# A change to a kernel

A Trainium2 kernel in raw Bass. Each change is traced through the code before it is run; then its result is given, and at the end why.

## The inputs

From the reference program:

~~~python
kernel_name = 'mk_adaln_d1_jaxref_r8_5e3a0b'
~~~

The reference program's inputs, by name, type and shape:

~~~text
L0_attn_x: float32 [4, 1024, 128]
L0_attn_W_q: float32 [128, 128]
L0_attn_W_k: float32 [128, 128]
L0_attn_W_v: float32 [128, 128]
L0_attn_W_o: float32 [128, 128]
L0_ffn_sg: float32 [352, 128]
L0_ffn_su: float32 [352, 128]
L0_ffn_sd: float32 [128, 352]
L0_ffn_rg: float32 [7, 352, 128]
L0_ffn_ru: float32 [7, 352, 128]
L0_ffn_rd: float32 [7, 128, 352]
L0_ffn_wr: float32 [7, 128]
L0_ffn_rb: float32 [7]
L0_c: float32 [4, 128]
L0_wmod: float32 [128, 768]
~~~

## The kernel

This version passes the check below. Parts that the changes do not touch are left out, as marked.

~~~python
from contextlib import ExitStack
import numpy as np
import concourse.bass as bass
from concourse import mybir
F32 = mybir.dt.float32
BF16 = mybir.dt.bfloat16
I32 = mybir.dt.int32
F32R = mybir.dt.float32r
ALU = mybir.AluOpType
ACT = mybir.ActivationFunctionType
AX = mybir.AxisListType
B, S, D = 4, 1024, 128
NH, DK = 16, 8
HQ = 4
NG = NH // HQ
NQ = B * NG
T = 128
TB = S // T
NT = B * TB
CH = 512
NP = 3
RUNS = ((0, NP), (0, 2), (0, 1))
KR = sum(b - a for a, b in RUNS) * DK
HG = 64
KS = HG - NP
HC = HQ // 2
VW = 32
NE, NI = 7, 352
EX = NE + 1
IC = [(0, 128), (128, 128), (256, 96)]
EPS = 1e-5
SCALE = float(DK) ** -0.5
LOW = -3.0e38
CG = CH // T
DW = CH // 2
KW = S + DW
TOP = 2
GRP = 2
GB = B // GRP
GT = NT // GRP
GC = GB * S // CH
NC = GRP * GC
STG = (TOP * GB * S + NE * (T - 1)) // T
ST = GRP * STG
RW = D + 2 * NE
SB = 4
SU = 3 * SB
CST, _at = {}, 0
for _name, _w in (("before", T), ("ones", T), ("steps", GT), ("tiles", STG), ("token", NT), ("pad", RW), ("spare", ST)):
# ... lines 50 to 57 stand in the diff
    [(3, 0, CH, True)],
    [(4, CH, T, True), (6, CH, 3 * T, True)],
    [(7, CH, CH, True)],
# ... lines 61 to 70 stand in the diff
    return [tuple(sorted(rows[k:k + 2])) for k in range(0, len(rows), 2)]
def whole_pieces(j, paired):
    masked = [("masked", 2 * j + g, tuple((q, k0, w) for q, k0, w, _ in bank))
              for bank in HEAD_BANKS if bank[0][3] for g in range(2)]
    return masked + [("plain", 2 * j + g, ((q, 0, CH),)) for q in range(CG, TB) if q not in paired for g in range(2)]
def left_pieces(j, paired):
    return [("left", 2 * j + g, rows) for rows in halves(paired) for g in range(2)]
def early_pieces(j, paired):
    inner, units, out = whole_pieces(j, paired), halves(paired), []
    for t, rows in enumerate(units):
        part = inner[len(inner) * t // len(units):len(inner) * (t + 1) // len(units)]
        out += [("diff", 2 * j + g, rows) for g in range(2)] + part[:2]
        out += [("left", 2 * j + g, rows) for g in range(2)] + part[2:]
    return out
def piece_cost(kind, what):
    return len(what) * (DW + 75) if kind == "left" else sum(w + 70 for _, _, w in what)
def quad_pieces(n):
    near = [(n + 1,) + x for x in left_pieces(0, PAIRED[0]) + whole_pieces(1, PAIRED[1]) + left_pieces(1, PAIRED[1])]
# ... lines 89 to 110 stand in the diff
        for u in units[1:]:
            order += [("turn", u), ("project", u - 1)]
        order.append(("project", units[-1]))
        first = 3 * SLOTS if n == NQ - 2 else 2
        plan += [(first + k * (NS * SLOTS - first - 2) // len(order), kind, n, None, u)
# ... lines 116 to 122 stand in the diff
        out += [e for e in plan if e[0] == x]
    return out
def first_pieces():
    out = [(None, kind, 0, h, what) for j in range(HC) for kind, h, what in early_pieces(j, range(CG, TB))]
    out.append((None, "shift", 0, None, None))
    early = early_pieces(0, PAIRED[0])
    return out + [(None, kind, 1, h, what) for kind, h, what in early if kind != "left"]
RING_PIECES, RING_AT = [], {}
for _n, _pieces in [("first", first_pieces())] + [(n, quad_pieces(n)) for n in range(NQ)] + [("last", [(None, "norm", NQ - 1, None, 1)])]:
    RING_AT[_n] = range(len(RING_PIECES), len(RING_PIECES) + len(_pieces))
    RING_PIECES += _pieces
RING_INDEX = {e[1:]: x for x, e in enumerate(RING_PIECES)}
BY_ACT = {kind: [x for x, e in enumerate(RING_PIECES) if e[1] == kind] for kind in ("shift", "diff")}
BY_DVE = [x for x, e in enumerate(RING_PIECES) if e[1] not in BY_ACT]
TAKEN = {x: t for which in (BY_DVE, *BY_ACT.values()) for t, x in enumerate(which)}
LEFT_OF = {(e[2], e[3], q): x for x, e in enumerate(RING_PIECES) if e[1] == "left" for q in e[4]}
ABOVE = [[(RING_PIECES[x][2], RING_PIECES[x][3], q) for q in RING_PIECES[x][4]] for x in BY_ACT["diff"]]
ABOVE += [[(n + ahead, 2 * j + g, q) for g in range(2)] for n in range(NQ) for _, (ahead, j, q) in sorted(DIFF_AT.items()) if n + ahead < NQ]
ABOVE_AT = {key: t for t, keys in enumerate(ABOVE) for key in keys}
SHIFT_STEP = {RING_PIECES[x][2]: RING_PIECES[x][0] // SLOTS for x in BY_ACT["shift"] if RING_PIECES[x][0] is not None}
LAST_MAX = {n: max(x for x, e in enumerate(RING_PIECES) if e[2] == n and e[3] is not None) for n in range(NQ)}
FIRST_MAX = {n: min(x for x, e in enumerate(RING_PIECES) if e[2] == n and e[3] is not None) for n in range(NQ)}
def adaln_block(nc, x_d, wq_d, wk_d, wv_d, wo_d, sw_g_d, sw_u_d, sw_d_d, wr_d, rb_d, c_d, wmod_d,
                cos_d, sin_d, eye_d, tri_d, cst_d, ones_d, out_d):
    qs_d = nc.dram_tensor("q_parts_scratch", [NQ, NP, DK * HQ, S], BF16, kind="Internal").ap()
    ks_d = nc.dram_tensor("k_parts_scratch", [NQ, NP, DK * HQ, KW], BF16, kind="Internal").ap()
    slot_d = nc.dram_tensor("slot_rows_scratch", [ST * T, RW], F32, kind="Internal").ap()
    y_d = nc.dram_tensor("routed_results_scratch", [TOP * B * S + ST * T, D], F32, kind="Internal").ap()
    ctx = ExitStack()
    with ctx:
# ... lines 153 to 182 left out
        oT = sb("oT", [D, 2, CH])
        wr = sb("wr", [D, NE])
        hT = sb("hT", [D, 2, CH])
        att = ExitStack()
        v_all = sb("v_all", [T, NQ, TB, HQ * DK], at=att)
        qa, ka = [None] * 3, [None] * 3
        for m in (1, 2, 0):
            qa[m] = sb(f"qa{m}", [128, HC * S], BF16, at=att)
            ka[m] = sb(f"ka{m}", [128, HC * KW], BF16, at=att)
        above = sb("above", [T, HQ, TB - CG, DW], at=att)
        kd = sb("kd", [128, 2, DW], at=att)
        sb("spare", [T, 12 * CH - T - HQ * (TB - CG) * DW - 2 * DW - 3 * HC * DW // 2], at=att)
        v4 = [sb(f"v4_{m}", [T, TB, HQ, VW], at=att) for m in range(3)]
        tri = sb("tri", [T, CH], at=att)
        rowmax = [sb(f"rowmax{m}", [T, HQ, TB], at=att) for m in range(3)]
        leftmax = [sb(f"leftmax{m}", [T, HQ, TB - CG], at=att) for m in range(3)]
        mparts = [sb(f"mparts{m}", [HQ * TB, NP, T], BF16, at=att) for m in range(3)]
        mrest = sb("mrest", [HQ * TB, T], at=att)
        mneg = sb("mneg", [HQ * TB, T], at=att)
        junk = sb("junk", [T, RING, CH], at=att)
        outT = sb("outT", [128, 2, CH], at=att)
        recip = sb("recip", [T, CG, HQ], at=att)
# ... lines 205 to 212 left out
        cos = sb("cos", [128, S], at=pre)
        sin = sb("sin", [128, S], at=pre)
        rot = sb("rot", [128, 2, 2, 2, CH], at=pre)
        qk_parts = sb("qk_parts", [128, 2, 2, NP, KW], BF16, at=pre)
        pre.close()
        probs = [sb(f"probs{m}", [T, HQ, CH], at=att) for m in range(4)]
# ... lines 219 to 221 left out
        wds = sb("wds", [128, len(IC), D], at=att)
        wds_gated = sb("wds_gated", [128, B, len(IC), D], at=att)
# ... lines 224 to 232 left out
        wd = sb("wd", [128, NE, len(IC), D], at=moe)
# ... lines 234 to 250 left out
        slot = sb("slot", [T, TOP, NT], I32, at=moe)
# ... lines 252 to 257 left out
        sgs = sb("sgs", [128, 3, CH], at=shared_only)
        hid = sb("hid", [128, 2, len(IC), CH], at=shared_only)
# ... lines 260 to 264 left out
        hidT = sb("hidT", [128, 2, len(IC), T], at=moe)
        y_s = sb("y_s", [T, SB, D], at=moe)
        ps = ctx.enter_context(nc.psum_tensor("ps", [128, 8, CH], F32))
# ... lines 268 to 291 left out
        s_seen_act, s_seen_pool, s_seen_dve = sem("s_seen_act"), sem("s_seen_pool"), sem("s_seen_dve")
# ... lines 293 to 305 left out
        s_qk_in = [sem(f"s_qk_in{m}") for m in range(3)]
# ... lines 307 to 320 left out
        s_scores = sem("s_scores")
        s_exp = sem("s_exp")
        s_mask = sem("s_mask")
        s_pv = sem("s_pv")
# ... lines 325 to 387 left out
        def quad(i, r):
            return 3 * i + r
# ... lines 390 to 395 left out
        def ring_taken(eng, x):
            if x >= 0:
                eng.wait_ge({"shift": s_shift_free, "diff": s_above}.get(RING_PIECES[x][1], s_ring_free), TAKEN[x] + 1)
# ... lines 399 to 405 left out
        def tile(i, r, lag):
            t = SU * i + (r - lag)
            if isinstance(t, int) and not 0 <= t < ST:
# ... lines 409 to 412 left out
        GROUPED = 7
# ... lines 414 to 417 left out
        def needs(eng, semaphore, value):
            if not (isinstance(value, int) and value <= 0):
                eng.wait_ge(semaphore, value)
        @block.sync
        def _(sp):
# ... lines 423 to 429 left out
            for m in range(3):
                for g in range(2):
                    sp.dma_start(ka[m][g * HG + KR:(g + 1) * HG, :], ones_d.bitcast(BF16)).then_inc(s_ones, 16)
                    sp.dma_start(qa[m][g * HG + KR:g * HG + KS, :], ones_d[0:KS - KR, 0:HC * S // 2].bitcast(BF16)).then_inc(s_ones, 16)
            def spill(b):
                for p, cut in enumerate((s_hi, s_mid, s_parts)):
                    for w, scr in enumerate((qs_d, ks_d)):
# ... lines 437 to 441 left out
                        sp.dma_start(dst, qk_parts[:, b % 2, w, p, 0:KW if w else S]).then_inc(s_spill[b % 2], 16)
            def load_quad(i, r):
                n, m = quad(i, r), r % 3
                q = qs_d[n].rearrange("p (d j g) s -> g (p d) j s", j=HC, g=2)
                k = ks_d[n].rearrange("p (d j g) s -> g (p d) j s", j=HC, g=2)
                for g in range(2):
                    at = g * HG
                    for first, stop in RUNS:
                        rows_in = (stop - first) * DK
                        q0, k0 = first * DK, (NP - stop) * DK
                        dst_q = qa[m][at:at + rows_in, :].rearrange("r (j s) -> r j s", j=HC)
                        dst_k = ka[m][at:at + rows_in, :].rearrange("r (j s) -> r j s", s=KW)
                        sp.dma_start(dst_q, q[g, q0:q0 + rows_in, :, :]).then_inc(s_qk_in[m], 16)
                        sp.dma_start(dst_k, k[g, k0:k0 + rows_in, :, :]).then_inc(s_qk_in[m], 16)
                        at += rows_in
            def load_shift(i, r):
                m = r % 3
                sp.wait_ge(s_mparts, quad(i, r) + 1)
                for g in range(2):
                    for p in range(NP):
                        row = g * HG + KS + p
                        sp.dma_start(qa[m][row:row + 1, :].rearrange("o (a t) -> o a t", t=T),
                                     mparts[m][g * HC * TB:(g + 1) * HC * TB, p, :]).then_inc(s_m_in[m], 16)
# ... lines 465 to 475 left out
            for c, (i0, w) in enumerate(IC):
                sp.dma_start(wds[0:w, c, :], sw_d_d[0, i0:i0 + w, :]).then_inc(s_wds, 16)
            def body(i, r):
                n = quad(i, r)
                if not (isinstance(i, int) and n + 2 >= NQ):
                    if not (isinstance(i, int) and n == 0):
                        sp.wait_ge(s_scores, n * (2 * NS))
                    load_quad(i, r + 2)
                if not (isinstance(i, int) and n + 1 >= NQ):
                    load_shift(i, r + 1)
                if isinstance(i, int) and n == NQ - 2:
                    pad0, _ = CST["pad"]
# ... lines 488 to 501 left out
            for c, (i0, w) in enumerate(IC):
# ... lines 503 to 524 left out
            yv = y_d[ST * T:ST * T + TOP * B * S, :].rearrange("(k t p) d -> k p t d", k=TOP, p=T)
# ... lines 526 to 544 left out
        def _(pool):
            for m in range(3):
                nc.gpsimd.memset(v4[m][:], 0.0).then_inc(s_vzero, 1)
            pool.wait_ge(s_vzero, 3)
            for m in range(3):
                nc.gpsimd.memset(v4[m][:, :, :, DK:DK + 1], 1.0).then_inc(s_vzero, 1)
            pool.wait_ge(s_vzero, 6)
            def values(i, r):
                m = r % 3
                nc.gpsimd.tensor_copy(v4[m][:, :, :, 0:DK],
                                      v_all[:, bass.ds(quad(i, r), 1), :, :].rearrange("p n k (h d) -> p (n k) h d", h=HQ)
                                      ).then_inc(s_v4, 1)
            for n in range(2 * B):
                b, cols = n // 2, slice(n % 2 * CH, (n % 2 + 1) * CH)
                if n % 2 == 0:
                    pool.wait_ge(s_sum, n * 2 + 2)
                    k_rows = rot[:, 0, 1, 0, :]
                    nc.gpsimd.tensor_tensor(kd[:, 0, :], k_rows[:, 0:DW], k_rows[:, DW:CH], ALU.subtract).then_inc(s_kd, 1)
                for w in range(2):
                    pool.wait_ge(s_mid, n * 2 + w + 1)
                    pool.sem_inc(s_seen_pool, 1)
                    nc.gpsimd.tensor_tensor(qk_parts[:, b % 2, w, 2, cols], rot[:, n % 2, w, 1, :], qk_parts[:, b % 2, w, 1, cols],
                                            ALU.subtract).then_inc(s_parts, 1)
                if n % 2 == 0:
                    pool.wait_ge(s_kd_hi, b + 1)
                    nc.gpsimd.tensor_tensor(kd[:, 1, :], kd[:, 0, :], qk_parts[:, b % 2, 1, 0, S:KW], ALU.subtract).then_inc(s_kd_rest, 1)
                else:
                    pool.wait_ge(s_kd_mid, b + 1)
                    nc.gpsimd.tensor_tensor(qk_parts[:, b % 2, 1, 2, S:KW], kd[:, 1, :], qk_parts[:, b % 2, 1, 1, S:KW],
# ... lines 574 to 576 left out
            def gates():
                pool.wait_ge(s_raw, 4)
                pool.wait_ge(s_in, 16 * 5)
                for k, g in enumerate((gate_a, gate_b)):
                    row = g[:].rearrange("p b d -> p (b d)")
                    sign, mag = gtmp[:, 0, :], gtmp[:, 1, :]
                    nc.gpsimd.tensor_scalar(sign, row, 0.0, 2.0, ALU.is_ge, ALU.mult).then_inc(s_gsign, 1)
# ... lines 584 to 586 left out
                    nc.gpsimd.tensor_tensor(mag, row, sign, ALU.mult).then_inc(s_gmag, 1)
                    pool.wait_ge(s_gmag, 2 * k + 1)
                    nc.gpsimd.tensor_scalar(mag, mag, 0.25, None, ALU.max).then_inc(s_gmag, 1)
                    pool.wait_ge(s_gmag, 2 * k + 2)
                    nc.gpsimd.tensor_tensor(row, sign, mag, ALU.mult).then_inc(s_gates, 1)
                    pool.wait_ge(s_gates, k + 1)
                nc.gpsimd.tensor_scalar(mod2_rows[:, 1, :, :], mod2_rows[:, 1, :, :], 1.0, None, ALU.add).then_inc(s_gates, 1)
                nc.gpsimd.tensor_tensor(wo_gated[:], wo[:].unsqueeze(1).to_broadcast((D, B, D)), gate_a[:], ALU.mult).then_inc(s_wo, 1)
                pool.wait_ge(s_gates, 3)
            def shared_weights(n):
                if n == 0:
                    pool.wait_ge(s_ws_hi, 1)
                    nc.gpsimd.tensor_tensor(ws_lo[:], w_raw[:, 0, :, :], ws_hi[:].bitcast(F32), ALU.subtract).then_inc(s_ws_lo, 1)
                else:
                    c, (i0, w) = n - 1, IC[n - 1]
                    pool.wait_ge(s_wds, 16 * len(IC))
                    nc.gpsimd.tensor_tensor(wds_gated[0:w, :, c, :], wds[0:w, c:c + 1, :].to_broadcast((w, B, D)),
                                            gate_b[0:w, :, :], ALU.mult).then_inc(s_wds_gated, 1)
            def shift_parts(n):
                part = [mparts[n % 3][:, p, :] for p in range(NP)]
                pool.wait_ge(s_shift_free, n + 1)
                nc.gpsimd.tensor_tensor(mrest[:], mneg[:], part[0], ALU.subtract).then_inc(s_mrest, 1)
                pool.wait_ge(s_mrest, n + 1)
                nc.gpsimd.tensor_copy(part[1], mrest[:]).then_inc(s_mid_part, 1)
                pool.wait_ge(s_mid_part, n + 1)
                nc.gpsimd.tensor_tensor(part[2], mrest[:], part[1], ALU.subtract).then_inc(s_mparts, 1)
                pool.wait_ge(s_mparts, n + 1)
            def body(i, r):
                n = quad(i, r)
                if not (isinstance(i, int) and n + 1 >= NQ):
# ... lines 617 to 634 stand in the diff
            def scatter(k, t):
                nc.gpsimd.indirect_dma_start(slot_d, bass.IndirectOffsetOnAxis(ap=slot[:, k, t:t + 1], axis=0),
                                             rows[:, t, :], None).then_inc(s_scatter[t // GT], 16)
            def modulate_rows(n):
                b, ts = n * CG // TB, slice(n * CG, (n + 1) * CG)
                pool.wait_ge(s_tp2, n + 1)
                pool.sem_inc(s_seen_pool, 1)
                nc.gpsimd.tensor_tensor(rows[:, ts, 0:D], rows[:, ts, 0:D],
                                        mod2_rows[:, 1, b:b + 1, :].to_broadcast((T, CG, D)), ALU.mult).then_inc(s_scaled, 1)
                pool.wait_ge(s_scaled, n + 1)
                pool.sem_inc(s_seen_pool, 1)
                nc.gpsimd.tensor_tensor(rows[:, ts, 0:D], rows[:, ts, 0:D],
                                        mod2_rows[:, 0, b:b + 1, :].to_broadcast((T, CG, D)), ALU.add).then_inc(s_rows, 1)
            for n in range(GC):
                modulate_rows(n)
            pool.wait_ge(s_rows, GC)
            pool.wait_ge(s_pad_out, 16)
            for k in range(TOP):
                pool.wait_ge(s_slot, k + 1)
                for t in range(GT):
                    scatter(k, t)
            pool.wait_ge(s_rows_second, NC - GC)
            def scatter_second(n):
                k, t = n // GT, GT + n % GT
                if n % GT == 0:
                    pool.wait_ge(s_slot, TOP + k + 1)
                scatter(k, t)
            ahead = 8
            for n in range(ahead):
                scatter_second(n)
            pool.wait_ge(s_expert, GRP)
            def slot_step(i, r):
# ... lines 667 to 677 left out
                if at:
# ... lines 679 to 681 left out
                    pool.sem_inc(s_seen_pool, 1)
# ... lines 683 to 686 left out
            for s in range(-2, 2 * SU):
                slot_step(0, s)
                if ahead + s + 2 < TOP * GT:
                    scatter_second(ahead + s + 2)
# ... lines 691 to 700 left out
        def _(act):
# ... lines 702 to 710 left out
            for g, ts in enumerate(FIRST_PART):
# ... lines 712 to 720 left out
            def modulate(n):
                b, u = n // 2, n % 2
                act.wait_ge(s_tp, n + 1)
                act.sem_inc(s_seen_act, 1)
                nc.scalar.activation(hT[:, u, :], ps[:, u, :], ACT.Identity, scale=mod1[:, 0, b:b + 1],
                                     bias=mod1[:, 1, b:b + 1]).then_inc(s_hT, 1)
            def project(n):
                b, u, cols = n // 2, n % 2, slice(n % 2 * CH, (n % 2 + 1) * CH)
# ... lines 729 to 731 left out
                if u == 1:
                    act.wait_ge(s_kd_rest, b + 1)
                    nc.scalar.activation(qk_parts[:, b % 2, 1, 1, S:KW], kd[:, 1, :], ACT.Copy).then_inc(s_kd_mid, 1)
# ... lines 735 to 737 left out
                if u == 0:
                    act.wait_ge(s_kd, b + 1)
                    nc.scalar.activation(qk_parts[:, b % 2, 1, 0, S:KW], kd[:, 0, :], ACT.Copy).then_inc(s_kd_hi, 1)
                act.wait_ge(s_v, n + 1)
                act.sem_inc(s_seen_act, 1)
# ... lines 743 to 748 left out
            for n in range(2 * B):
                if n + 3 < 2 * B:
                    normalise1(n + 3)
                project(n)
                if n + 2 < 2 * B:
                    modulate(n + 2)
            act.wait_ge(s_modps, 1)
            for bank, dst in enumerate((gate_a[:], gate_b[:], mod2_rows[:, 0, :, :], mod2_rows[:, 1, :, :])):
                nc.scalar.activation(dst, ps[:, bank, :].rearrange("p (b d) -> p b d", b=B), ACT.Copy).then_inc(s_raw, 1)
            def shift_out(n):
                x = RING_INDEX["shift", n, None, None]
                neg = ps[0:HQ * TB, ring_bank(x), 0:T]
                ring_written(act, x)
                if n:
                    act.wait_ge(s_mparts, n)
                nc.scalar.activation(mneg[:], neg, ACT.Copy, scale=-1.0)
                nc.scalar.activation(mparts[n % 3][:, 0, :], neg, ACT.Copy, scale=-1.0).then_inc(s_shift_free, 1)
            def room_above(keys):
                if keys[0][0]:
                    ring_taken(act, max(LEFT_OF[n - 1, h, q] for n, h, q in keys))
            def keep_above(x):
                _, _, n, h, rows = RING_PIECES[x]
                room_above(ABOVE[TAKEN[x]])
                ring_written(act, x)
                nc.scalar.activation(above[:, h, rows[0] - CG:rows[-1] - CG + 1, :],
                                     ps[:, ring_bank(x), 0:len(rows) * DW].rearrange("p (q w) -> p q w", w=DW), ACT.Relu).then_inc(s_above, 1)
            def keep_beside(n, s, p):
                ahead, j, q = DIFF_AT[s, p]
                if n + ahead < NQ:
                    room_above(ABOVE[ABOVE_AT[n + ahead, 2 * j, q]])
# ... lines 779 to 805 stand in the diff
                        nc.scalar.activation(ws_hi[:], w_raw[:, 0, :, :], ACT.Copy).then_inc(s_ws_hi, 1)
            for x in RING_AT["first"]:
                if RING_PIECES[x][1] == "diff":
                    keep_above(x)
                elif RING_PIECES[x][1] == "shift":
                    shift_out(0)
            quads(act, body)
            def deviation(g):
                ts = PART[g]
                act.wait_ge(s_var2, g + 1)
                nc.scalar.activation(rstd[:, ts], rstd[:, ts], ACT.Sqrt).then_inc(s_std2, 1)
            def normalise(n):
                act.wait_ge(s_rstd2, 1 if n * CG < PART[0].stop else 2)
                for t in range(n * CG, (n + 1) * CG):
                    last = nc.scalar.activation(rows[:, t, 0:D], xs[:, t, :], ACT.Identity, scale=rstd[:, t:t + 1],
                                                bias=nbias[:, t:t + 1])
                last.then_inc(s_xn2, 1)
            def modulate2(n):
                b, u = n * CG // TB, n % 2
                act.wait_ge(s_tp2, n + 1)
                needs(act, s_lg, n - 3)
                needs(act, s_split2, n - 3)
                act.sem_inc(s_seen_act, 1)
                nc.scalar.activation(turned(n), ps[:, TURN[u], :], ACT.Identity, scale=mod2[:, 0, b:b + 1],
                                     bias=mod2[:, 1, b:b + 1]).then_inc(s_hT2, 1)
                nc.scalar.activation(h2_hi[:, n * CH:(n + 1) * CH], ps[:, TURN[u], :], ACT.Identity,
                                     scale=mod2[:, 0, b:b + 1], bias=mod2[:, 1, b:b + 1]).then_inc(s_h2_hi, 1)
            def first_part(e):
                act.wait_ge(s_wraw[e % 2], 32 * (e // 2 + 1))
                nc.scalar.activation(w_hi[:, e, :, :], w_raw[:, e % 2, :, :], ACT.Copy).then_inc(s_whi, 1)
# ... lines 836 to 838 left out
            def silu(n):
                for c, (i0, w) in enumerate(IC):
                    g = n * len(IC) + c
                    act.wait_ge(s_gu, g + 1)
                    needs(act, s_hid, g - len(IC) + 1)
# ... lines 844 to 883 left out
            def slot_step(i, r):
                at = tile(i, r, -1)
                if at:
                    t, j, _ = at
# ... lines 888 to 892 left out
                if at:
                    t, j, _ = at
# ... lines 895 to 899 left out
                if at:
# ... lines 901 to 905 left out
                    act.sem_inc(s_seen_act, 1)
                    nc.scalar.activation(y_s[:, j, :], ps[:, 6, 0:D], ACT.Copy, scale=s_weight[:, bass.ds(t, 1)]).then_inc(s_y, 1)
                at = tile(i, r, 1)
                if at:
                    t, j, _ = at
# ... lines 911 to 914 left out
                    w = IC[2][1]
# ... lines 916 to 918 left out
        def _(dve):
# ... lines 920 to 925 left out
            dve.sem_inc(s_prod, 2)
            dve.sem_inc(s_hT, 2)
# ... lines 928 to 931 left out
            def variance(ts, done):
                m0, q0, m1, q1 = stats[:, ts, 1], stats[:, ts, 2], stats[:, ts, 4], stats[:, ts, 5]
                link(V.drain())
                V.tensor_tensor(part_a[:, ts], m0, m1, ALU.subtract)
                V.tensor_tensor(part_b[:, ts], q0, q1, ALU.add)
# ... lines 937 to 960 left out
            dve.sem_inc(s_mod, 1)
# ... lines 962 to 973 left out
            for n in range(2 * B):
                b, u, cols = n // 2, n % 2, slice(n % 2 * CH, (n % 2 + 1) * CH)
# ... lines 976 to 997 left out
            def masked_maxima(m, bank, h, parts):
                at = 0
                for q, k0, w in parts:
                    last = V.tensor_tensor_reduce(out=junk[:, bank - 5, at:at + w], in0=ps[:, bank, at:at + w],
                                                  in1=tri[:, CH - w:CH], scale=1.0, scalar=LOW, op0=ALU.add, op1=ALU.max,
# ... lines 1003 to 1008 left out
            def ring_item(x):
                _, kind, n, h, what = RING_PIECES[x]
# ... lines 1011 to 1014 left out
                if h is not None:
                    row = h % 2 * HC + h // 2
                    dve.sem_inc(s_seen_dve, 1)
                    if kind == "masked":
                        last = masked_maxima(m, bank, row, what)
                    elif kind == "left":
                        dve.wait_ge(s_above, max(ABOVE_AT[n, h, q] for q in what) + 1)
                        for k, q in enumerate(what):
                            cols = slice(k * DW, (k + 1) * DW)
# ... lines 1024 to 1040 left out
                elif kind == "norm":
# ... lines 1042 to 1044 left out
                    src = ps[:, bank, :].rearrange("p (j h w) -> p j h w", j=CG, h=HQ)
# ... lines 1046 to 1048 left out
                    V.tensor_tensor(dst.rearrange("p j n (h d) -> p (j n) h d", h=HQ), src[:, :, :, 0:DK],
                                    recip[:].unsqueeze(3).to_broadcast((T, CG, HQ, DK)), ALU.mult).then_inc(s_ring_free, 1)
                    dve.sem_inc(s_link, 1)
# ... lines 1052 to 1069 left out
            def second2(n):
                cols = slice(n * CH, (n + 1) * CH)
                dve.wait_ge(s_h2_hi, n + 1)
                dve.sem_inc(s_seen_dve, 1)
# ... lines 1074 to 1094 left out
            def ranks(g):
# ... lines 1096 to 1099 left out
                for j in range(NE):
# ... lines 1101 to 1103 left out
                    if j < NE - 1:
                        last = V.tensor_tensor(beats[:, :, j + 1:NE, j], pj.to_broadcast((T, GT, NE - 1 - j)),
                                               x[:, :, j + 1:NE], ALU.is_ge)
# ... lines 1107 to 1110 left out
            def weights(g):
# ... lines 1112 to 1116 left out
                V.scalar_tensor_tensor(rows[:, GTILES[g], D + NE:RW], rank[:], float(B * S),
                                       over(table("token")[:, GTILES[g]], NE), ALU.mult, ALU.add)
            def prefix(g):
                dve.wait_ge(s_prefix, g + 1)
                total = ps[:, GROUPED, GT * NE:2 * GT * NE].rearrange("p (t e) -> p t e", t=GT)
                V.tensor_copy(tot[:], total)
                link(V.tensor_copy(scan[:, 0, :, :], total))
# ... lines 1124 to 1130 left out
            def starts(g, incl):
# ... lines 1132 to 1141 left out
                end = tend[:, cur, :]
                link(V.tensor_tensor(tbase[:], end, tcount[:], ALU.subtract))
                link(V.tensor_scalar(tbase[:], tbase[:], float(T), float(g * STG * T), ALU.mult, ALU.add))
                return end
            def slots(g, incl):
# ... lines 1147 to 1151 left out
                for k in range(TOP):
# ... lines 1153 to 1155 left out
                    V.tensor_copy(slot[:, k, GTILES[g]], slot_f[:, k, :]).then_inc(s_slot, 1)
            def experts(g, end):
                link(V.tensor_tensor(passed[:], table("tiles", 1).unsqueeze(2).to_broadcast((1, STG, NE)),
                                     end[0:1, :].unsqueeze(1).to_broadcast((1, STG, NE)), ALU.is_ge))
                link(V.reduce_sum(expert_f[:], passed[:], AX.X))
                V.tensor_scalar(expert[:, g * STG:(g + 1) * STG], expert_f[:], float(NE - 1), None, ALU.min).then_inc(s_expert, 1)
            def modulate_rows(n):
                b, ts = n * CG // TB, chunk(n)
                dve.wait_ge(s_tp2, n + 1)
                dve.sem_inc(s_seen_dve, 1)
# ... lines 1166 to 1169 left out
            def hidden(n, c):
                g, (i0, w) = n * len(IC) + c, IC[c]
# ... lines 1172 to 1199 left out
            end = starts(0, incl)
            hidden(1, 0)
            slots(0, incl)
            hidden(1, 1)
            experts(0, end)
# ... lines 1205 to 1246 left out
            end = starts(1, incl)
            hidden(6, 2)
            shared_sum(5)
            slots(1, incl)
            hidden(7, 0)
            second_part(4)
            experts(1, end)
# ... lines 1254 to 1270 left out
            def slot_step(i, r):
                at = tile(i, r, -1)
                if at:
                    t, j, _ = at
# ... lines 1275 to 1278 left out
                if at:
                    t, j, _ = at
# ... lines 1281 to 1284 left out
                if isinstance(i, int) and first_combine <= r < first_combine + 3 * GC:
# ... lines 1286 to 1294 left out
        def _(pe):
            MM = nc.tensor.matmul
            pe.wait_ge(s_wmod, 16)
            pe.wait_ge(s_csilu, 1)
            for k, j in enumerate((0, 1, 3, 4)):
                last = MM(ps[:, 7, k * B:(k + 1) * B], wmod[:, j, :], c_s[:], start=True, stop=True)
# ... lines 1301 to 1312 left out
            for n in range(2 * B):
                u = n % 2
                pe.wait_ge(s_hT, n + 3)
                for w, mat in enumerate((wq, wk)):
                    pe.wait_ge(s_prod, n * 2 + w + 1)
                    for j in range(2):
                        last = MM(ps[:, 2 + 2 * w + j, :], mat[:, j, :], hT[:, u, :], start=True, stop=True)
# ... lines 1320 to 1324 left out
                for j in range(CG):
                    last = MM(ps[:, 6 + u, j * D:(j + 1) * D], hT[:, u, j * T:(j + 1) * T], wv[:], start=True, stop=True)
# ... lines 1327 to 1331 left out
            for bank, j in enumerate((2, 5, 3, 4)):
                for b in range(B):
                    last = MM(ps[:, bank, b * D:(b + 1) * D], c_b[:, b, :], wmod[:, j, :], start=True, stop=True)
            last.then_inc(s_modps, 1)
            def row_scores(m, bank, h, parts):
                g0, c0, d0 = h % 2 * HG, h // 2 * S, h // 2 * KW
                at = 0
                for q, k0, w in parts:
                    last = MM(ps[:, bank, at:at + w], qa[m][g0:g0 + KS, c0 + q * T:c0 + (q + 1) * T],
                              ka[m][g0:g0 + KS, d0 + k0:d0 + k0 + w], start=True, stop=True)
                    at += w
                return last
            def ring_write(x):
                _, kind, n, h, what = RING_PIECES[x]
                m, bank = n % 3, ring_bank(x)
                ring_taken(pe, x - RING)
                if h is not None:
                    if x == FIRST_MAX[n]:
                        pe.wait_ge(s_qk_in[m], (n // 3 + 1) * (2 * 2 * len(RUNS) * 16))
                    parts = what
                    if kind in ("diff", "left"):
                        parts = tuple((q, S if kind == "diff" else DW, DW) for q in what)
                    last = row_scores(m, bank, h, parts)
                elif kind == "turn":
                    b, u = what // 2, what % 2
                    for j in range(CG):
                        last = nc.tensor.transpose(ps[:, bank, j * T:(j + 1) * T], o_rows[:, u * CG + j, b, :], eye[:])
                elif kind == "project":
                    b, u = what // 2, what % 2
                    pe.wait_ge(s_wo, 1)
                    ring_taken(pe, RING_INDEX["turn", n, None, what])
                    for j in range(CG):
                        last = MM(ps[:, bank, j * D:(j + 1) * D], oT[:, u, j * T:(j + 1) * T], wo_gated[:, b, :],
                                  start=True, stop=True)
                elif kind == "shift":
                    pe.wait_ge(s_rowmax, n + 1)
                    last = nc.tensor.transpose(ps[0:HQ * TB, bank, 0:T],
                                               rowmax[m][:].rearrange("p h q -> p (h q)"), eye[:])
                else:
                    pe.wait_ge(s_outT, 2 * n + what + 1)
                    for j in range(CG):
                        last = nc.tensor.transpose(ps[:, bank, j * T:(j + 1) * T], outT[:, what, j * T:(j + 1) * T], eye[:])
                last.then_inc(s_ring, 1)
            pe.wait_ge(s_v_free, 2 * B)
            pe.wait_ge(s_ones, 16 * 3 * 2 * 2)
# ... lines 1377 to 1395 stand in the diff
                first = isinstance(i, int) and n == 0
                pe.wait_ge(s_m_in[m], (third(i, r) + 1) * (16 * 2 * NP))
                todo, group = list(RING_AT[n]), [None]
                def ring_entries(slot):
                    while todo and RING_PIECES[todo[0]][0] <= slot:
# ... lines 1401 to 1419 stand in the diff
                        last.then_inc(s_scores, 1)
                        ring_entries(s * SLOTS + pair)
                    if s >= 2:
                        values_product(i, r, s - 2)
                    elif not first:
                        values_product(i, r - 1, NS - 2 + s)
                    ring_entries(s * SLOTS + 2)
            pe.wait_ge(s_raw, 4)
            quads(pe, body)
            values_product(5, 0, NS - 2)
            values_product(5, 0, NS - 1)
            ring_write(RING_AT["last"][0])
            pe.wait_ge(s_ring_free, len(BY_DVE))
            b = B - 1
            for u in range(2):
                for j in range(CG):
                    last = nc.tensor.transpose(ps[:, u, j * T:(j + 1) * T],
                                               o_rows[:, u * CG + j, b, :], eye[:])
                last.then_inc(s_ot, 1)
            def turn_normalised(n):
                u = n % 2
                pe.wait_ge(s_xn2, n + 1)
                if n < 2:
                    pe.wait_ge(s_ring_free, len(BY_DVE))
                else:
                    pe.wait_ge(s_h2_hi, n - 1)
                    pe.wait_ge(s_lg_free, n - 1)
                for j in range(CG):
                    last = nc.tensor.transpose(ps[:, TURN[u], j * T:(j + 1) * T], rows[:, n * CG + j, 0:D], eye[:])
                last.then_inc(s_tp2, 1)
            def router(n):
                pe.wait_ge(s_h2_hi, n + 1)
                for j in range(CG):
                    last = MM(ps[:, TURN[n % 2], j * NE:(j + 1) * NE], turned(n)[:, j * T:(j + 1) * T], wr[:], start=True, stop=True)
                last.then_inc(s_lg, 1)
            def counts(g):
                pe.wait_ge(s_sel, g + 1)
                needs(pe, s_slot, TOP * g)
                for name, at in (("before", 0), ("ones", 1)):
                    c0, w = CST[name]
                    last = MM(ps[:, GROUPED, at * GT * NE:(at + 1) * GT * NE], cst[:, c0:c0 + w],
                              sel[:, GTILES[g], :].rearrange("p t e -> p (t e)"), start=True, stop=True)
                last.then_inc(s_prefix, 1)
            def gate_up(n, pieces=range(len(IC))):
                cols = slice(n * CH, (n + 1) * CH)
                for c in pieces:
                    i0, w = IC[c]
                    at = n * len(IC) + c
                    needs(pe, s_hid, at - 1)
                    pe.wait_ge(s_split2, n + 1)
                    for g in range(2):
                        trio = ((ws_hi, h2_hi[:, cols]), (ws_lo, h2_hi[:, cols]), (ws_hi, h2_lo[:, cols]))
                        for k, (wt, ht) in enumerate(trio):
                            last = MM(ps[0:w, 2 * (at % 2) + g, :], wt[:, g, i0:i0 + w], ht, start=(k == 0), stop=(k == 2))
                    last.then_inc(s_gu, 1)
            def down(n):
                pe.wait_ge(s_hid, (n + 1) * len(IC))
                needs(pe, s_shared, n)
                for j in range(CG):
                    for c, (i0, w) in enumerate(IC):
                        last = MM(ps[:, 4, j * D:(j + 1) * D], hid[0:w, n % 2, c, j * T:(j + 1) * T],
                                  wds_gated[0:w, n * CG // TB, c, :], start=(c == 0), stop=(c == len(IC) - 1))
                last.then_inc(s_dn, 1)
            turn_normalised(0)
            for u in range(2):
                pe.wait_ge(s_oT, u + 1)
                for j in range(CG):
                    last = MM(ps[:, 2 + u, j * D:(j + 1) * D], oT[:, u, j * T:(j + 1) * T], wo_gated[:, b, :], start=True, stop=True)
# ... lines 1488 to 1496 left out
            pe.wait_ge(s_wds_gated, len(IC))
# ... lines 1498 to 1526 left out
            pe.wait_ge(s_wd, 16 * len(IC))
# ... lines 1528 to 1530 left out
            def expert_of(i, t, r):
                if r in known and r >= 0 and known[r][0] is i:
# ... lines 1533 to 1537 left out
            def slot_step(i, r):
# ... lines 1539 to 1546 left out
                if at:
                    t, j, _ = at
                    t2 = j % 2
                    e = expert_of(i, t, r)
                    if isinstance(t, int) and t == ST - 1:
                        pe.wait_ge(s_h_lo, t + 1)
                    for k, (ht, wt) in enumerate(((h_hi, w_hi), (h_hi, w_lo), (h_lo, w_hi))):
                        for g in range(2):
                            last = MM(ps[:, 1 + 2 * t2 + g, 0:NI], ht[:, t2, :], wt[:, bass.ds(e, 1), g, :],
# ... lines 1556 to 1558 left out
                if at:
                    t, j, _ = at
# ... lines 1561 to 1564 left out
                    for c, (i0, w) in enumerate(IC):
                        last = MM(ps[:, 6, 0:D], hidT[0:w, t2, c, :], wd[0:w, bass.ds(e, 1), c, :],
                                  start=(c == 0), stop=(c == len(IC) - 1))
                    last.then_inc(s_sdn, 1)
                at = tile(i, r, 1)
                if at:
                    t, j, _ = at
                    t2 = j % 2
                    pe.wait_ge(s_shid, t + 1)
                    for c, (i0, w) in enumerate(IC):
# ... lines 1575 to 1578 left out
def kernel(L0_attn_x, L0_attn_W_q, L0_attn_W_k, L0_attn_W_v, L0_attn_W_o, L0_ffn_sg, L0_ffn_su, L0_ffn_sd,
# ... lines 1580 to 1582 left out
    def rows(w, swap):
        w = np.asarray(w).reshape(NG, HQ, DK, D)
# ... lines 1585 to 1590 left out
    ang = np.arange(S, dtype=np.float32)[:, None] * freq[None, :].astype(np.float32)
    dim = np.arange(D) // (HQ * NG)
    cos = np.cos(ang)[:, dim // 2].T
    sin = np.sin(ang)[:, dim // 2].T * np.where(dim % 2 == 0, -1.0, 1.0)[:, None]
    tri = np.zeros((T, CH), np.float32)
    tri[:, CH - T:] = np.where(np.arange(T)[None, :] > np.arange(T)[:, None], LOW, 0.0)
    cst = {"before": np.arange(T)[:, None] < np.arange(T)[None, :], "ones": np.ones((T, T)),
           "steps": np.tile(T * np.arange(GT), (T, 1)), "tiles": np.tile(np.arange(STG), (T, 1)),
# ... lines 1599 to 1604 left out
    vals = [
        np.asarray(L0_attn_x).reshape(B * S, D), both(L0_attn_W_q), both(L0_attn_W_k),
# ... lines 1607 to 1610 left out
        cos.astype(np.float32), sin.astype(np.float32), np.eye(128, dtype=np.float32), tri, cst,
        np.repeat(np.array([0] * (KS - KR) + [0x3F803F80] * NP, np.uint32)[:, None], HC * KW // 2, axis=1).view(np.float32),
# ... lines 1613 to 1615 left out
    for name, a in zip(_INS, vals):
        a = np.ascontiguousarray(a)
        arrays[f"in_{name}"] = a
        args.append(nc.dram_tensor(f"in_{name}", a.shape, mybir.dt.from_np(a.dtype), kind="ExternalInput").ap())
    out = nc.dram_tensor("out", (B * S, D), F32, kind="ExternalOutput").ap()
    adaln_block(nc, *args, out)
    r = run_bass_kernel_spmd(nc, [arrays], core_ids=[0])
    return r.results[0]["out"].reshape(B, S, D)
~~~

## The check

Each version is built for the chip and then run in the instruction-level simulator with its race detector on. The run must end, and the outputs must be finite and agree with the reference within bounds. A version can fail by a data race, a semaphore race, a deadlock, NaN or inf, wrong values, a read of memory that it has not written, or a refusal by the build. The simulator fills memory that was never written with NaN and refuses most reads of bytes that still belong to an earlier tile.

## Change 1, to the kernel above

~~~diff
--- before.py
+++ after.py
@@ -50,8 +50,19 @@
     CST[_name] = (_at, _w)
     _at += _w
 CSTW = _at
-STEPS = [(c, k, max(0, k - CG * c) * T) for c in range(S // CH) for k in range(CG * (c + 1))]
+def key_tile(c, k, at=None):
+    q0 = max(0, k - CG * c) * T
+    return c, k, q0, q0 if at is None else at
+STEPS = [[key_tile(0, 0)], [key_tile(0, 2)], [key_tile(0, 1), key_tile(0, 3, 0)],
+         [key_tile(1, 0)], [key_tile(1, 1)], [key_tile(1, 2)], [key_tile(1, 6)], [key_tile(1, 3)], [key_tile(1, 4)],
+         [key_tile(1, 5), key_tile(1, 7, 0)]]
 NS = len(STEPS)
+FROM = [min(at for _, _, _, at in tiles) for tiles in STEPS]
+UNTIL = [max(at + CH - q0 for _, _, q0, at in tiles) for tiles in STEPS]
+CHUNK_END = [sum(tiles[0][0] <= c for tiles in STEPS) for c in range(S // CH)]
+MASKED = [sum(k >= CG * c for tiles in STEPS[:s + 1] for c, k, _, _ in tiles) for s in range(NS)]
+assert sorted(t[:2] for tiles in STEPS for t in tiles) == [(c, k) for c in range(S // CH) for k in range(CG * (c + 1))]
+assert all(sum(CH - q0 for _, _, q0, _ in tiles) == UNTIL[s] - FROM[s] for s, tiles in enumerate(STEPS))
 HEAD_BANKS = [
     [(0, 0, T, True), (2, 0, 3 * T, True)],
     [(1, 0, 2 * T, True), (5, CH, 2 * T, True)],
@@ -61,10 +72,9 @@
 ] + [[(q, 0, CH, False)] for q in range(CG, TB)]
 assert TB == 2 * CG == 8 and sum(w for bank in HEAD_BANKS for _, _, w, _ in bank) == T * TB * (TB + 1) // 2
 SLOTS = 3
-STEP_COST = 60
 RING = 3
 PAIRED = ((7, 6), (7, 6))
-SPARE_BANKS = (tuple((s, p) for s in (NS - 2, NS - 1) for p in range(2)), tuple((s, p) for s in (CG - 2, CG - 1) for p in range(2)))
+SPARE_BANKS = [[(s, p) for s in range(NS) if STEPS[s][0][0] == 1 - j and FROM[s] >= DW for p in range(2)] for j in range(HC)]
 DIFF_AT = {at: (2 - j, j, q) for j in range(2) for at, q in zip(SPARE_BANKS[j], PAIRED[j])}
 def halves(rows):
     rows = sorted(rows, reverse=True)
@@ -89,22 +99,18 @@
     far = [(n + 2,) + x for x in whole_pieces(0, PAIRED[0])]
     whole = sum(piece_cost(k, w) for _, k, _, w in near + far)
     near, far = near if n + 1 < NQ else [], far if n + 2 < NQ else []
-    slots, total = [], 0
-    for s, (_, _, q0) in enumerate(STEPS):
-        for j in range(SLOTS):
-            total += STEP_COST + CH - q0
-            slots.append((total, s * SLOTS + j))
+    slots = [((x + 1) / (NS * SLOTS), x) for x in range(NS * SLOTS)]
     plan, at = [], 0
     for k, (group, kind, h, what) in enumerate(near + far):
-        slot = next((x for end, x in slots if at < end * whole / total), NS * SLOTS - 1)
+        slot = next((x for end, x in slots if at < end * whole), NS * SLOTS - 1)
         if kind == "left" and h >= 2:
-            slot = max(slot, CG * SLOTS)
-        if near and k == len(near) + min(3, len(far)):
+            slot = max(slot, (SPARE_BANKS[1][0][0] + 1) * SLOTS)
+        if near and k == len(near) + min(1, len(far)):
             plan.append((slot, "shift", n + 1, None, None))
         plan.append((slot, kind, group, h, what))
         at += piece_cost(kind, what)
     if near and not far:
-        plan.append((8 * SLOTS, "shift", n + 1, None, None))
+        plan.append((7 * SLOTS, "shift", n + 1, None, None))
     units = {NQ - 2: range(4), NQ - 1: range(4, 2 * (B - 1))}.get(n, ())
     if units:
         order = [("turn", units[0])]
@@ -116,7 +122,7 @@
                  for k, (kind, u) in enumerate(order)]
     out = []
     for x in range(NS * SLOTS):
-        if x == 3 * SLOTS and n:
+        if x == 4 * SLOTS and n:
             out.append((x, "norm", n - 1, None, 1))
         if x == 7 * SLOTS:
             out.append((x, "norm", n, None, 0))
@@ -617,18 +623,19 @@
                     if not (isinstance(i, int) and n == 0):
                         pool.wait_ge(s_pv, n * NS - (NS - 1))
                     values(i, r + 1)
-                for s, (c, k, q0) in enumerate(STEPS):
-                    if s == CG and 1 <= n <= 1 + len(IC):
+                for s, tiles in enumerate(STEPS):
+                    if s == CHUNK_END[0] and 1 <= n <= 1 + len(IC):
                         shared_weights(n - 1)
                     if n + 1 < NQ and s == SHIFT_STEP[n + 1]:
                         shift_parts(n + 1)
-                    if k < CG * c:
-                        continue
-                    pool.wait_ge(s_exp, n * (2 * NS) + 2 * (s + 1))
-                    pool.sem_inc(s_seen_pool, 1)
-                    p = probs[s % 4][:, :, 0:T]
-                    nc.gpsimd.affine_select(out=p, in_=p, compare_op=ALU.is_ge, fill=0.0, base=0,
-                                            pattern=[[0, HQ], [1, T]], channel_multiplier=-1).then_inc(s_mask, 1)
+                    for c, k, q0, at in tiles:
+                        if k < CG * c:
+                            continue
+                        pool.wait_ge(s_exp, n * (2 * NS) + 2 * (s + 1))
+                        pool.sem_inc(s_seen_pool, 1)
+                        p = probs[(n * NS + s) % 4][:, :, at - FROM[s]:at - FROM[s] + T]
+                        nc.gpsimd.affine_select(out=p, in_=p, compare_op=ALU.is_ge, fill=0.0, base=0,
+                                                pattern=[[0, HQ], [1, T]], channel_multiplier=-1).then_inc(s_mask, 1)
             gates()
             shift_parts(0)
             quads(pool, body)
@@ -779,27 +786,27 @@
                     nc.scalar.activation(above[:, 2 * j:2 * j + 2, q - CG, :], ps[:, 2 * p:2 * p + 2, 0:DW], ACT.Relu).then_inc(s_above, 1)
             def copy_out(i, r, c):
                 n = quad(i, r)
-                act.wait_ge(s_pv, n * NS + CG + c * 2 * CG)
+                act.wait_ge(s_pv, n * NS + CHUNK_END[c])
                 if n:
                     ring_written(act, RING_INDEX["norm", n - 1, None, c])
                 nc.scalar.activation(outT[:, c, :], ps[:, 4, :], ACT.Copy).then_inc(s_outT, 1)
             def body(i, r):
                 n = quad(i, r)
                 first = isinstance(i, int) and n == 0
-                for s, (c, k, q0) in enumerate(STEPS):
+                for s in range(NS):
                     if not (first and s < 4):
                         act.wait_ge(s_pv, n * NS + s - 3)
                     for h in range(2):
                         act.wait_ge(s_scores, n * (2 * NS) + 2 * s + h + 1)
                         if (s, h) in DIFF_AT:
                             keep_beside(n, s, h)
-                        nc.scalar.activation(probs[s % 4][:, 2 * h:2 * h + 2, 0:CH - q0], ps[:, 2 * h:2 * h + 2, q0:CH],
+                        nc.scalar.activation(probs[(n * NS + s) % 4][:, 2 * h:2 * h + 2, 0:UNTIL[s] - FROM[s]], ps[:, 2 * h:2 * h + 2, FROM[s]:UNTIL[s]],
                                              ACT.Exp, scale=SCALE).then_inc(s_exp, 1)
                     if n + 1 < NQ and s == SHIFT_STEP[n + 1]:
                         shift_out(n + 1)
                     if s == 1 and not first:
                         copy_out(i, r - 1, 1)
-                    if s == 5:
+                    if s == CHUNK_END[0] + 1:
                         copy_out(i, r, 0)
                     if s == 7 and first:
                         act.wait_ge(s_ws_in, 32)
@@ -1377,19 +1384,20 @@
             for x in RING_AT["first"]:
                 ring_write(x)
             def values_product(i, r, s):
-                c, k, q0 = STEPS[s]
-                n, m = quad(i, r), r % 3
+                n, m, c = quad(i, r), r % 3, STEPS[s][0][0]
                 pe.wait_ge(s_exp, n * (2 * NS) + 2 * s + 2)
-                if k >= CG * c:
-                    diag = s if c == 0 else s - NS + 2 * CG
-                    pe.wait_ge(s_mask, n * (2 * CG) + diag + 1)
+                if any(k >= CG * c for _, k, _, _ in STEPS[s]):
+                    pe.wait_ge(s_mask, n * (2 * CG) + MASKED[s])
                 if s == 0:
                     pe.wait_ge(s_v4, n + 1)
-                if k == 0 and not (isinstance(i, int) and n == 0 and c == 0):
+                begins, ends = s == 0 or s == CHUNK_END[0], s + 1 in CHUNK_END
+                if begins and not (isinstance(i, int) and n == 0 and c == 0):
                     pe.wait_ge(s_outT, 2 * n + c)
-                for h in range(HQ):
-                    last = MM(ps[VW * h:VW * (h + 1), 4, q0:CH], v4[m][:, k, h, :], probs[s % 4][:, h, 0:CH - q0],
-                              start=(k == 0), stop=(k == CG * (c + 1) - 1))
+                for _, k, q0, at in STEPS[s]:
+                    p0 = at - FROM[s]
+                    for h in range(HQ):
+                        last = MM(ps[VW * h:VW * (h + 1), 4, q0:CH], v4[m][:, k, h, :], probs[(n * NS + s) % 4][:, h, p0:p0 + CH - q0],
+                                  start=begins, stop=ends and k == STEPS[s][-1][1])
                 last.then_inc(s_pv, 1)
             def body(i, r):
                 n, m = quad(i, r), r % 3
@@ -1401,19 +1409,21 @@
                         h = RING_PIECES[todo[0]][3]
                         ring_write(todo.pop(0))
                         group[0] = h % 2 if h is not None else None
-                for s, (c, kb, q0) in enumerate(STEPS):
+                for s, tiles in enumerate(STEPS):
                     for pair in range(HC):
                         if not (first and s == 0):
                             pe.wait_ge(s_exp, n * (2 * NS) + 2 * s + pair - 1)
-                        for g in ((1, 0) if group[0] == 0 else (0, 1)):
-                            at = pair * S
-                            last = MM(ps[:, 2 * pair + g, q0:CH],
-                                      ka[m][g * HG:(g + 1) * HG, pair * KW + kb * T:pair * KW + (kb + 1) * T],
-                                      qa[m][g * HG:(g + 1) * HG, at + c * CH + q0:at + (c + 1) * CH], start=True, stop=True)
-                            group[0] = g
+                        order = (1, 0) if group[0] == 0 else (0, 1)
+                        for c, kb, q0, at in tiles:
+                            for g in order:
+                                last = MM(ps[:, 2 * pair + g, at:at + CH - q0],
+                                          ka[m][g * HG:(g + 1) * HG, pair * KW + kb * T:pair * KW + (kb + 1) * T],
+                                          qa[m][g * HG:(g + 1) * HG, pair * S + c * CH + q0:pair * S + (c + 1) * CH], start=True, stop=True)
+                        group[0] = order[1]
                         ahead, j, q = DIFF_AT.get((s, pair), (NQ, 0, 0))
                         if n + ahead < NQ:
                             far = (n + ahead) % 3
+                            pe.wait_ge(s_qk_in[far], ((n + ahead) // 3 + 1) * (2 * 2 * len(RUNS) * 16))
                             for g in (1 - group[0], group[0]):
                                 last = MM(ps[:, 2 * pair + g, 0:DW], qa[far][g * HG:g * HG + KS, j * S + q * T:j * S + (q + 1) * T],
                                           ka[far][g * HG:g * HG + KS, j * KW + S:j * KW + KW], start=True, stop=True)
~~~

### Trace

1. Hunks in diff order.
 - STEPS becomes a list of tile lists, 10 steps instead of 12. FROM, UNTIL, CHUNK_END and MASKED are new.
 - STEP_COST goes. SPARE_BANKS is derived from FROM, which moves DIFF_AT.
 - quad_pieces: uniform slots, a new floor for late "left" pieces, and new places for "shift" and "norm".
 - Pool: masks loop over tiles, and `probs` is indexed by `(n * NS + s) % 4`.
 - ACT: copy_out counts on s_pv, the exp range FROM..UNTIL, and the copy_out step.
 - PE values_product: two tiles per step, with new start/stop flags, mask counts and s_outT waits.
 - PE scores: two tiles per bank, group order, and an added s_qk_in wait before the diff products.

2. Tables. Step 1 is (0,2), columns 256..512. Step 2 is (0,1) at 128..512 plus (0,3) at 0..128. Step 6 is (1,6) at 256..512. Step 9 is (1,5) at 128..512 plus (1,7) at 0..128. The others are full width. So FROM = 0,256,0,0,0,0,256,0,0,0, UNTIL is always 512, and CHUNK_END = [3, 10]. MASKED = 1,2,4,4,4,4,5,5,6,8. Both asserts hold: step 1 gives 256 = 512-256, and step 2 gives 384+128 = 512.

3. SPARE_BANKS[0] is steps of chunk 1 with FROM >= 256, so (6,0),(6,1). SPARE_BANKS[1] is (1,0),(1,1). Each matches the two rows of PAIRED, so DIFF_AT has four entries: step 1 for n+1 (heads 2,3) and step 6 for n+2 (heads 0,1).

4. Score banks: can two starts in one bank hurt? In step 2 both tiles go to `ps[:, 2 * pair + g, ...]` with start=True. The Trainium skill's PSUM page says a first matmul clears written bits, not data. Neither tile accumulates later, and their columns 128..512 and 0..128 are disjoint. Bank 2*pair+g is only ever written by row half g, so no two row tiles meet in a bank. The reuse wait `2 * s + pair - 1` names the exp of step s-1 for that pair. `last` is reassigned by the second tile and by the diff products, so s_scores follows all of them in matmul order.

5. Could exp read unwritten columns? ACT reads FROM..UNTIL. Step 2 covers 0..512 wholly; steps 1 and 6 read 256..512. Their columns 0..256 are read only by keep_beside, after the diff products fill `0:DW`. Nothing unwritten is reached.

6. probs slots. With NS = 10, s % 4 would collide across groups; the index is now G % 4 with G = n*10+s on ACT, Pool and PE alike. ACT waits `s_pv >= n * NS + s - 3`, which is the product of step G-4. For n=1, s=0 that is slot 2 and count 7, so step 6 (slot 2) has been consumed. For n=15, s=9: G=159, slot 3, count 156, which finishes step 155, also slot 3.

7. Masks. Tile (0,1) in step 2 masks columns 128:256 and tile (0,3) masks 0:128. Each is the first T queries from q0, so the pattern t >= p is the diagonal block. Eight increments per group remain; PE waits n*8+4 at step 2 and n*8+8 at step 9, so both masks of a double step are counted.

8. Accumulation in bank 4. Does any start clear a partial sum? `begins` is true at s=0 and s=3, both single tiles with q0=0, so each head's quadrant gets its full 512 columns first. Later tiles only add, in order k = 0,2,1,3 and 0,1,2,6,3,4,5,7. `p0 = at - FROM[s]` gives 0 for (0,2), 128 and 0 for the doubles, matching where exp put them. Stops fall on k=3 and k=7. The order is harmless.

9. Draining bank 4. values_product(3) waits s_outT >= 2n+1, raised by copy_out(0) on ACT after the exps of step 4, itself waiting s_pv >= 10n+3. PE issues product 2 in step 4 and product 3 in step 5, so no cycle. Product 0 of group n waits 2n, from copy_out(n-1,1) at ACT step 1; that needs 10n products, and PE issues product 9 of n-1 in step 1, before product 0 in step 2.

10. Norm pieces. (n-1, 1) sits at slot 12, step 4, and needs s_outT 2n, met after ACT step 1. (n, 0) at slot 21 needs 2n+1, met after ACT step 4. copy_out's ring waits point to norms from the earlier group, already issued.

11. Plan. The near cost is 1324 + 8568 + 1324 = 11216, far is 8568, whole is 19784. The two late "left" pieces begin at 9892, slot 15, above the floor of 6. The first far piece lies at 11216, slot 17, and the second at 11868, also 17; shift goes there, so SHIFT_STEP is 5. For n=14, far is empty but `whole` was taken beforehand, so near still ends by slot 17, ahead of the shift at slot 21 (step 7). Could shift wait for maxima that PE has yet to issue? No: every near piece precedes it.

12. shift_out on ACT follows the exps of step 5, and PE writes the shift after the scores of step 5 and product 3. The piece three entries later, which needs the shift taken, depends only on ACT having passed step 5. Pool runs shift_parts at s=5, between masks of steps 2 and 6. No circle forms.

13. `above`. At step 1 of n, keep_beside writes heads 2,3 of n+1 after LEFT_OF[n, ...]; those pieces ran at slots 15 or so of group n-1, or in first_pieces for n=0. At step 6 it writes heads 0,1 of n+2 after LEFT_OF[n+1, ...], issued at slots 0 and 1 of group n. ABOVE lists sorted DIFF_AT, the order ACT executes, so the s_above counts agree.

14. Is `qa[far]` loaded? For n+2 the load is issued once s_scores reaches 20n, in group n. The new wait asks for ((n+2)//3+1)*192 on s_qk_in, and load_quad gives 2*3*2*16 = 192. The next load into that slot starts only after the scores of group n+2. load_shift for the current group precedes it on the queue, and PE already needed that.

15. Remaining waits: sp uses n*(2*NS); values uses s_pv >= 10n-9, past all of group n-2. The final copy_out of group 15 lies in left-out lines and carries no verdict.

16. Forecast. No fault was found. The riskiest access is the diff product at step 6 reading the freshly loaded `qa[far]`, closed by the added `pe.wait_ge(s_qk_in[far], ...)`; next is probs reuse across groups, closed by `(n * NS + s) % 4` with its s_pv wait. The version should pass.

Verdict before the run: it passes the check (chance of passing: 88 in 100).

### Result

The version passed the check. It also gave the right result on a Trainium2 chip.

## Why change 1 passed

A near version failed with a data race:

~~~text
RaceCondition: Single-core race (core 0)
WRITE(probs0) without proper synchronization with prior op READ(probs0) which is PE instruction #359, but this WRITE is only synchronized with PE instructions through #352.
Prior Instruction I-9741 :  PE Matmult wait:S[s_mask]>=6 out=[dt.float32@ps_set+2048:[[4096, 32], [1, 512]]] in=[dt.float32@probs0_set:[[2048, 128], [1, 512]], dt.float32@v4_0_set+512:[[1024, 128], [1, 32]]] start_tensor_calc=False stop_tensor_calc=False tile_size=(128, 32) tile_position=(0, 0) 
[cut]
~~~

From that version to this one:

~~~diff
--- before.py
+++ after.py
@@ -634,5 +634,5 @@
                         pool.wait_ge(s_exp, n * (2 * NS) + 2 * (s + 1))
                         pool.sem_inc(s_seen_pool, 1)
-                        p = probs[s % 4][:, :, at - FROM[s]:at - FROM[s] + T]
+                        p = probs[(n * NS + s) % 4][:, :, at - FROM[s]:at - FROM[s] + T]
                         nc.gpsimd.affine_select(out=p, in_=p, compare_op=ALU.is_ge, fill=0.0, base=0,
                                                 pattern=[[0, HQ], [1, T]], channel_multiplier=-1).then_inc(s_mask, 1)
@@ -801,5 +801,5 @@
                         if (s, h) in DIFF_AT:
                             keep_beside(n, s, h)
-                        nc.scalar.activation(probs[s % 4][:, 2 * h:2 * h + 2, 0:UNTIL[s] - FROM[s]], ps[:, 2 * h:2 * h + 2, FROM[s]:UNTIL[s]],
+                        nc.scalar.activation(probs[(n * NS + s) % 4][:, 2 * h:2 * h + 2, 0:UNTIL[s] - FROM[s]], ps[:, 2 * h:2 * h + 2, FROM[s]:UNTIL[s]],
                                              ACT.Exp, scale=SCALE).then_inc(s_exp, 1)
                     if n + 1 < NQ and s == SHIFT_STEP[n + 1]:
@@ -1397,5 +1397,5 @@
                     p0 = at - FROM[s]
                     for h in range(HQ):
-                        last = MM(ps[VW * h:VW * (h + 1), 4, q0:CH], v4[m][:, k, h, :], probs[s % 4][:, h, p0:p0 + CH - q0],
+                        last = MM(ps[VW * h:VW * (h + 1), 4, q0:CH], v4[m][:, k, h, :], probs[(n * NS + s) % 4][:, h, p0:p0 + CH - q0],
                                   start=begins, stop=ends and k == STEPS[s][-1][1])
                 last.then_inc(s_pv, 1)
~~~

The weak place is `probs` reuse across groups. STEPS shrinks from 12 to 10 entries. With 12, `s % 4` gave the same slot as a running step number; with 10 it does not.

Besides the step's `s_scores`, ACT waits `s_pv >= n * NS + s - 3` before the exps. At n=1, s=0 that is 7, so products 0 to 6 of group 0 are done. Under `s % 4`, step 0 writes slot 0, which step 8 of group 0 still uses; step 1 likewise meets step 9 with a count of 8. Under `(n * NS + s) % 4` step 0 of group 1 is 10, slot 2, last used by step 6, which count 7 covers.

The message fits. The prior read is of `probs0`, 512 columns wide, with `S[s_mask]>=6` and offset 512 in v4_0, which is 4 × 128, so k=4. That is `key_tile(1, 4)`, step 8 of group 0, where MASKED is 6. The writer's line is cut; it is likely the exp of step 0 in group 1. The deciding rule is the code's slot and count arithmetic, and the message confirms that the race detector objects.

The three lines differ together on ACT, Pool and PE. The near version on a chip: not run.

The trace in hindsight. Step 6 decided it: slot 2 with count 7 at n=1, s=0 is recounted and right, although step 16 ranked this second.

The access ranked first is less exposed. The first piece of n+2 sits at slot 17, step 5, and there `if x == FIRST_MAX[n]:` already makes PE wait for the same load count before the diff product of step 6.

Step 4 is false in "only ever written by row half g": the projection writes `ps[:, 2 + 2 * w + j, :]` with no row-half slice. It holds within the group loop.

Step 12 is false for n=14 in "Pool runs shift_parts at s=5, between masks of steps 2 and 6": slot 21 gives s=7, after the mask of step 6.

Step 15 left the final copy_out, in left-out lines, open; the whole run passed.

To carry over. When the number of steps per group changes, check every buffer slot chosen by the step within the group against a wait that counts steps across groups: here `s % 4` was safe with 12 steps and raced with 10.
